# A change to a kernel

A Trainium2 kernel in raw Bass. Each change is traced through the code before it is run; then its result is given, and at the end why.

## The inputs

From the reference program:

~~~python
kernel_name = 'mk_early_fusion_d1_tok_img256_r4_9b449a'
~~~

The reference program's inputs, by name, type and shape:

~~~text
x: float32 [128, 64, 64, 1]
txt: float32 [128, 32, 64]
L0_tok_p_w: float32 [3, 32]
L0_tok_p_b: float32 [32]
L0_tok_fw1: float32 [4, 32, 32, 12, 12, 2]
L0_tok_fw2: float32 [4, 32, 32, 12, 12, 2]
L0_tok_w_w: float32 [4, 32, 32]
L0_tok_w_b: float32 [4, 32]
L0_tok_bn_g: float32 [4, 32]
L0_tok_bn_b: float32 [4, 32]
L0_tok_q_w: float32 [32, 1]
L0_tok_q_b: float32 [1]
L0_attn_E: float32 [64, 256]
L0_attn_Dx: float32 [256, 64]
L0_attn_Dy: float32 [256, 64]
L0_ffn_Wr: float32 [64, 8]
L0_ffn_W1s: float32 [64, 256]
L0_ffn_b1s: float32 [256]
L0_ffn_W2s: float32 [256, 64]
L0_ffn_b2s: float32 [64]
L0_ffn_W1p: float32 [8, 64, 256]
L0_ffn_b1p: float32 [8, 256]
L0_ffn_W2p: float32 [8, 256, 64]
L0_ffn_b2p: float32 [8, 64]
~~~

## The kernel

This version passes the check below. Parts that the changes do not touch are left out, as marked.

~~~python
from contextlib import ExitStack
import numpy as np
import concourse.bass as bass
from concourse import mybir
F32 = mybir.dt.float32
ALU = mybir.AluOpType
ACT = mybir.ActivationFunctionType
AX = mybir.AxisListType
P = 128
S = 64
C = 32
G = P // C
PX = S * S
M1 = M2 = 12
KX = 2 * M1
MODES = M1 * M2
HALF = MODES // 2
CH = 512
NCH = PX // CH
NB = 18
# ... lines 21 to 24 left out
ACC = DCZ + 2
def shape_constants():
# ... lines 27 to 33 left out
    row[:, 16:16 + M2] = -np.sin(ang * np.outer(y, ky))
    dfty = np.stack([np.tile(row[32 * t:32 * t + 32], (4, 1)) for t in range(2)], 1)
    wt = np.where(ky == 0, 1.0, 2.0)[:, None] / S
    cy, sy = wt * np.cos(ang * np.outer(ky, y)), -wt * np.sin(ang * np.outer(ky, y))
    inv = np.zeros((32, S))
    for j in range(2):
# ... lines 40 to 46 stand in the diff
    last_y[:, M2] = 0.0
    dftx = np.zeros((P, 2, 2, 64))
    for g in range(G):
        for s in range(2):
            for a2 in range(2):
                for r in range(4):
                    for b in range(4):
                        p, x = 32 * g + 16 * a2 + 4 * r + b, 16 * r + 4 * (2 * s + a2) + b
                        c, sn = np.cos(ang * x * kx), np.sin(ang * x * kx)
                        for k in range(2):
                            cols, part = slice(16 * k, 16 * k + M1), slice(M1 * k, M1 * k + M1)
                            im = slice(32 + 16 * k, 32 + 16 * k + M1)
                            dftx[p, s, 0, cols], dftx[p, s, 1, cols] = c[part], sn[part]
                            dftx[p, s, 0, im], dftx[p, s, 1, im] = -sn[part], c[part]
# ... lines 61 to 68 stand in the diff
        col = 16 * a + 4 * r + x % 4
        last_x[:, 0:KX, 0, col], last_x[:, 0:KX, 1, col] = c, sn
        last_x[:, KX:2 * KX, 0, col], last_x[:, KX:2 * KX, 1, col] = -sn, c
    last_px = np.zeros((G, C, 8, 32))
    for g in range(G):
# ... lines 74 to 91 left out
    out = {
        "dfty": dfty, "dftx": dftx, "idftx": idftx.reshape(P, 2, S), "idfty": idfty, "eye": np.eye(P),
        "last_x": last_x.reshape(P, 2, S), "last_y": last_y.reshape(P, S), "last_px": last_px.reshape(P, 8, 32), "last_sp": last_sp,
        "groupsum": np.tile(np.eye(C), (4, 4)), "wtab": wtab / PX, "grid_px": px, "grid_ft": ft.reshape(2, 2, 3, 2, HALF),
# ... lines 96 to 98 left out
def at_least(eng, sem, value):
    if isinstance(value, int) and value <= 0:
        return
    eng.wait_ge(sem, value)
def walk(eng, n, body, head=2):
# ... lines 104 to 118 left out
class Semaphores:
    def __init__(self, ctx, nc):
        def sem(name):
            return ctx.enter_context(nc.semaphore(name))
# ... lines 123 to 135 left out
        self.fy_done = sem("fy_done")
        self.a_ready = sem("a_ready")
        self.t2_done = sem("t2_done")
        self.a2_ready = sem("a2_ready")
        self.fx_done = sem("fx_done")
        self.sp_ready = sem("sp_ready")
# ... lines 142 to 151 left out
        self.ix_done = sem("ix_done")
        self.s_ready = sem("s_ready")
        self.tt_done = sem("tt_done")
        self.t_ready = sem("t_ready")
        self.um_done = sem("um_done")
        self.uo_ready = sem("uo_ready")
# ... lines 158 to 163 left out
        self.aggr = sem("aggr")
# ... lines 165 to 170 left out
        self.yo_zero = sem("yo_zero")
        self.yo_ready = sem("yo_ready")
        self.xm_a = sem("xm_a")
# ... lines 174 to 183 stand in the diff
        self.pj_done = sem("pj_done")
        self.pj_ready = sem("pj_ready")
        self.pj_ready_v = sem("pj_ready_v")
# ... lines 187 to 191 left out
        self.next_in = sem("next_in")
# ... lines 193 to 213 left out
    def __init__(self, eng, sem, base=0):
        self.eng, self.sem, self.base, self.n = eng, sem, base, 0
    def then(self, ins):
        self.n += 1
        ins.then_inc(self.sem, 1)
        self.eng.wait_ge(self.sem, self.base + self.n)
# ... lines 220 to 246 left out
def turn_weights(eng, done, K, piece, earlier=None):
    w, tmp, base = K["mixw"], K["mixtmp"], 3 * (piece if earlier is None else earlier)
    k, t = piece // PIECES, piece % PIECES
    rows = slice(64 * k + C, 64 * k + 2 * C)
# ... lines 251 to 259 left out
def load_weights(eng, done, K, fw, layer, block):
    k = block // 2
    src = fw[k][layer].rearrange("i o x y r -> i (o x y) r")
# ... lines 263 to 266 left out
def image_phase(nc, sems, K, images, isp, fw, d):
    s = sems
    size, folds = C * MODES // PIECES, 2 * C * MODES // CH
    with ExitStack() as ctx:
        px = ctx.enter_context(nc.sbuf_tensor("im_u", [P, PX], F32))
        vt = ctx.enter_context(nc.sbuf_tensor("im_vt", [P, G, 1024], F32))
        at = ctx.enter_context(nc.sbuf_tensor("im_at", [P, 2, C, 32], F32))
# ... lines 274 to 277 left out
        ps = ctx.enter_context(nc.psum_tensor("im_ps", [P, 2, 4, CH], F32))
        gram, wflat = K["gram"], K["mixw"][:, :, :].rearrange("p m r -> p (m r)")
        block = ctx.enter_context(nc.Block())
# ... lines 281 to 310 left out
        def _(act):
# ... lines 312 to 318 left out
            with nc.allow_non_contiguous_dma("lifting weights, 128 words a piece"):
                for tile in ("lift_mix", "lift_px", "lift_st"):
                    for q in range(4):
                        rows, col = slice(C * q, C * q + C), 0 if tile == "lift_st" else C * q
                        act.dma_start(K[tile][rows, col:col + 3], d["p_w"].rearrange("j c -> c j")).then_inc(s.const_in, 16)
                        act.dma_start(K[tile][rows, col + 3:col + 4], d["p_b"].rearrange("(c o) -> c o", o=1)).then_inc(s.const_in, 16)
            act.wait_ge(s.sp_ready, 3)
# ... lines 326 to 328 left out
            nc.scalar.activation(px[:, :], flat, ACT.Square, accum_out=gram[:, 0:1]).then_inc(s.act_step, 1)
            act.wait_ge(s.act_step, 1)
            nc.scalar.activation(px[:, :], flat, ACT.Identity, accum_out=gram[:, 3:4]).then_inc(s.act_step, 1)
            for n in range(folds):
                act.wait_ge(s.pw_done, n + 1)
                nc.scalar.copy(wflat[:, CH * n:CH * n + CH], ps[:, 0, n % 4, :]).then_inc(s.pw_ready, 1)
            act.wait_ge(s.sp_out1, 64)
        @block.vector
        def _(dve):
            def pieces(first, last):
                for piece in range(first, last):
                    turn_weights(dve, s.w_fix, K, piece)
# ... lines 341 to 346 stand in the diff
                    turn_pixels(nc, vt, px[:, :], half, pair).then_inc(s.vt_ready, 1)
            dve.wait_ge(s.w_in, 16)
            pieces(0, 4)
            dve.wait_ge(s.fy_done, 1)
            for q in range(2):
                turn_rows(nc, at, ps[:, 0], q).then_inc(s.a2_ready, 1)
            pieces(4, 6)
            dve.wait_ge(s.fx_done, 1)
            turn_modes(nc, sp, ps[:, 1]).then_inc(s.sp_ready, 1)
            dve.wait_ge(s.sp_ready, 1)
            for k in range(2):
                nc.vector.tensor_copy(spx[:, :, M1 * k:M1 * k + M1, :],
                                      sp[:, :, :, 16 * k:16 * k + M1].rearrange("p g k x -> p g x k")).then_inc(s.sp_ready, 1)
# ... lines 360 to 362 left out
            for q in range(2):
                at_least(dve, s.step, q)
                nc.vector.tensor_tensor_reduce(vt[:, :, :].rearrange("p g m -> p (g m)"), flat, mid[:, q, :], 1.0, 0.0,
                                               ALU.mult, ALU.add, gram[:, 1 + q:2 + q]).then_inc(s.step, 1)
        @block.tensor
        def _(pe):
# ... lines 369 to 371 left out
            transform_y(nc, K, ps[:, 0], vt).then_inc(s.fy_done, 1)
# ... lines 373 to 385 left out
    B = K["images"]
# ... lines 387 to 396 left out
def mix_parameters(eng, s, K, par, layer):
    for g in range(G):
        rows = slice(C * g, C * g + C)
        for name in ("w_b", "bn_g", "bn_b"):
            eng.dma_start(K[name][rows, :], par[name][layer].rearrange("(c o) -> c o", o=1)).then_inc(s.par_in, 16)
def channel_weights(eng, s, K, par, layer, slot, done):
# ... lines 403 to 408 stand in the diff
        act.wait_ge(s.const_in, 128 * 2)
        for p in range(NP):
            act.wait_ge((s.in_a, s.in_b)[p % 2], 64 * (p // 2 + 1))
            nc.scalar.copy(view[:, :, 1, :, PB * p:PB * p + PB], raw[:, p % 2, 1].rearrange("p b (x k) -> p k x b", k=6)).then_inc(s.xm_a, 1)
    act.wait_ge(s.s_ready, 1)
    acc, junk, yb = K["acc"], M["junk"], M["yb"]
    for n in range(NB):
# ... lines 416 to 422 left out
        nc.scalar.activation(junk[:, 0, lo:CH], yb[:, nb, 0, lo:CH], ACT.Square,
                             accum_out=acc[:, Y2 + 2 * n:Y2 + 2 * n + 1]).then_inc(s.ms_done, 1)
        if n == 0:
            nc.scalar.activation(junk[64:P, 0, 0:P], yb[64:P, 0, 0, 0:P], ACT.Square,
                                 accum_out=acc[64:P, Y2 + 2 * NB:Y2 + 2 * NB + 1]).then_inc(s.st_done, 1)
        at_least(act, s.ms_done, 2 * n)
        act.wait_ge(s.ev_v, n + 1)
        nc.scalar.activation(junk[:, 1, :], unit(K, n, 1), ACT.Square,
                             accum_out=acc[:, Y2 + 2 * n + 1:Y2 + 2 * n + 2]).then_inc(s.ms_done, 1)
def mix_vector(nc, dve, s, K, M, first, raw):
    ve = nc.vector
    B = K["images"]
    acc, dc, junk, zc, yb, zb, view = K["acc"], K["dc"], M["junk"], M["zc"], M["yb"], M["zb"], spectra(K)
    ve.memset(acc[:, :], 0.0).then_inc(s.s_ready, 1)
    if first:
# ... lines 438 to 441 left out
        ve.tensor_copy(K["pwbd"][:, :], zb[:, 0, 1, 0:P]).then_inc(s.pw_ready, 1)
        dve.wait_ge(s.pw_done, 2)
        ve.tensor_copy(K["pst"][:, :], zb[:, 1, 1, 0:4]).then_inc(s.pw_ready, 1)
        dve.wait_ge(s.const_in, 128 * 2)
# ... lines 446 to 451 stand in the diff
                                       1.0, 0.0, ALU.mult, ALU.add, acc[rows, at:at + 1])
    for n in range(NB):
        nb = n % 2
# ... lines 455 to 460 left out
        product(n, 0, slice(P if n == 0 else 0, CH), slice(0, P), YZ + 2 * n).then_inc(s.zt_done, 1)
        if n == 0:
            product(n, 0, slice(0, P), slice(64, P), YZ + 2 * NB).then_inc(s.step, 1)
            ve.tensor_copy(zc[:, :], zb[0:C, 0, 0, 0:P]).then_inc(s.step, 1)
            dve.wait_ge(s.step, 2)
            ve.tensor_tensor_reduce(dc[:, :], zc[:, :], zc[:, :], 1.0, 0.0, ALU.mult, ALU.add,
                                    acc[0:C, DCZ + first:DCZ + first + 1]).then_inc(s.step, 1)
            dve.wait_ge(s.step, 3)
            ve.tensor_tensor(dc[:, :], zc[:, :], unit(K, 0, 0)[0:C, 0:P], ALU.add).then_inc(s.step, 1)
# ... lines 470 to 473 left out
        product(n, 1, slice(0, CH), slice(0, P), YZ + 2 * n + 1).then_inc(s.zt_done, 1)
        if n == 4:
            dve.wait_ge(s.zt_done, 10)
            for x in range(1, M1):
                at = B * ((x - 1) % 4)
                if x > 4:
                    dve.wait_ge(s.step, x)
                ve.tensor_tensor_reduce(junk[0:64, 3, at:at + B], view[0:64, 0, 0, x], view[0:64, 0, 1, M1 - x], 1.0, 0.0,
                                        ALU.mult, ALU.add, acc[0:64, PAIR + x - 1:PAIR + x]).then_inc(s.step, 1)
def mix_tensor(nc, pe, s, K, M, first):
    yb, zb, wv, view = M["yb"], M["zb"], M["wv"], spectra(K)
    if first:
        pe.wait_ge(s.w_in, 64)
        nc.tensor.matmul(zb[:, 0, 1, 0:P], K["lift_px"][:, :], K["wbd"][:, 0, :], start=True, stop=True).then_inc(s.pw_done, 1)
        nc.tensor.matmul(zb[:, 1, 1, 0:4], K["wbd"][:, 0, :], K["lift_st"][:, :], start=True, stop=True).then_inc(s.pw_done, 1)
        pe.wait_ge(s.pw_ready, 2)
# ... lines 490 to 499 stand in the diff
        for j in range(2):
            for r in range(2):
                for k in range(2):
                    rows = slice(64 * k + C * r, 64 * k + C * r + C)
                    at = 64 * j + C * r
                    ins = nc.tensor.matmul(zb[at:at + C, nb, k, :], zw[rows, rows], unit(K, n, j)[rows], start=True, stop=True)
# ... lines 506 to 509 left out
        pe.nop(nofuse=True)
        for x4 in range(4):
            x = 4 * xq + x4
            for j in range(2):
                for r in range(2):
                    for k in range(2):
                        rows = slice(64 * k, 64 * k + 64)
                        at = 64 * j + C * r
# ... lines 518 to 524 stand in the diff
    c = Chain(dve, s.n_step)
    c.then(ve.tensor_tensor(w[:, :], K["acc"][:, :], K["wtab"][:, :], ALU.mult))
    c.then(ve.tensor_reduce(t[:, 0:1], w[:, :], AX.X, ALU.add))
    c.then(ve.bn_stats(st[:, 0:6], K["dc"][:, :]))
    c.then(ve.bn_aggr(st[:, 6:8], st[:, 0:6]))
    if first:
        gram, pst = K["gram"], K["pst"]
        c.then(ve.memset(ones[:, :], 1.0))
# ... lines 533 to 541 stand in the diff
    c.then(ve.tensor_copy(t[:, 2:2 + width], ps[:, 0:width]))
    if first:
        c.then(ve.tensor_tensor(t[:, 9:10], pst[:, 0:1], t[:, 5:6], ALU.mult))
# ... lines 545 to 558 left out
    dve.sem_inc(s.aggr, 1)
# ... lines 560 to 562 left out
    c.then(ve.scalar_tensor_tensor(out=t[:, 13:14], in0=t[:, 3:4], scalar=1.0 / PX, in1=K["w_b"][:, 0:1],
                                   op0=ALU.mult, op1=ALU.add))
    c.then(ve.tensor_tensor(t[:, 13:14], K["w_b"][:, 0:1], t[:, 13:14], ALU.subtract))
    c.then(ve.tensor_tensor(t[:, 13:14], t[:, 13:14], scale, ALU.mult))
    c.then(ve.tensor_tensor(bias, K["bn_b"][:, 0:1], t[:, 13:14], ALU.add))
    dve.sem_inc(s.aggr, 1)
def norm_tensor(nc, pe, s, K, first, t, st, ones, ps):
# ... lines 570 to 587 stand in the diff
    return bass.AP(flat.tensor, flat.offset, [list(flat.ap[0]), [KX * B, 6], [1, G], [B, 32]])
def turn_spectrum(nc, K, yt, i):
    return nc.vector.transpose(yt[:, :, :, :], modes_window(K, i))
def layer_phase(nc, sems, tag, K, V, n, images, isp, par, fw, layer, scale_bias, grid_ft):
    s = sems
    first = images is not None
    scale, bias = scale_bias
    with ExitStack() as ctx:
        v = ctx.enter_context(nc.sbuf_tensor(f"p_v{tag}", [P, 3, PX], F32))
# ... lines 597 to 603 stand in the diff
        n_t = ctx.enter_context(nc.sbuf_tensor(f"n_t{tag}", [P, 16], F32))
        n_s = ctx.enter_context(nc.sbuf_tensor(f"n_s{tag}", [C, 8], F32))
        n_1 = ctx.enter_context(nc.sbuf_tensor(f"n_1{tag}", [P, P if first else 1], F32))
        u_in, u_out = [s.u_in0, s.u_in1, s.u_in2], [s.u_out0, s.u_out1, s.u_out2]
        loads = 8 if first else 1
        view = spectra(K)
        M = mix_buffers(K, ps, vt[:, :, :].rearrange("p g m -> p (g m)"))
        raw, PB = None, K["images"] // NP
        if first:
            raw = v[:, 1:3].rearrange("p q m -> p (q m)")[:, 0:4 * PB * HALF].rearrange("p (q j b m) -> p q j b m", q=2, j=2, m=HALF)
        block = ctx.enter_context(nc.Block())
        @block.sync
        def _(eng):
            def load(i):
# ... lines 618 to 624 stand in the diff
                    for g in range(G):
                        eng.dma_start(v[C * g:C * g + 1, b].rearrange("o (a r m) -> o a r m", a=4, r=4), img[g:g + 1])\
                            .then_inc(u_in[b], 16)
# ... lines 628 to 630 left out
            def store(i, half):
                b = i % 3
                eng.wait_ge(s.uo_ready, 4 * i + 2 * half + 2)
                for a in range(4):
                    rows, cols = slice(C * a, C * a + C), slice(CH * half, CH * half + CH)
                    eng.dma_start(V[i].rearrange("(g c) (a m) -> a c g m", g=G, a=4)[a][:, :, cols],
                                  v[rows, b].rearrange("p (g m) -> p g m", g=G)[:, :, cols]).then_inc(u_out[b], 16)
            if first:
                channel_weights(eng, s, K, par, layer, 0, s.w_in)
                eng.wait_ge(s.s_ready, 3)
                for q in range(2):
                    for k in range(2):
                        for ri in range(2):
                            at = 64 * k + C * ri + 1
                            for j in range(2):
                                eng.dma_start(raw[at:at + 3, q, j], grid_ft[k, ri, :, j].rearrange("p (o m) -> p o m", o=1)
                                              .broadcast_to([3, PB, HALF])).then_inc(s.const_in, 16)
                for p in range(NP):
# ... lines 649 to 651 left out
                    for k in range(2):
                        for ri in range(2):
                            at = 64 * k + C * ri
                            eng.dma_start(raw[at:at + 1, p % 2], isp[k, ri:ri + 1, :, PB * p:PB * p + PB])\
                                .then_inc((s.in_a, s.in_b)[p % 2], 16)
                mix_parameters(eng, s, K, par, layer)
                load(0)
                eng.wait_ge(s.xm_v, NP)
                eng.wait_ge(s.xm_a, NP)
# ... lines 661 to 666 stand in the diff
                channel_weights(eng, s, K, par, layer, 0, s.w_in)
            eng.wait_ge(s.zed_done, NB)
            channel_weights(eng, s, K, par, layer + 1, 1, s.next_in)
            eng.wait_ge(s.mix_done, NB)
            for i in range(n):
                if i < 4:
                    load_weights(eng, s.mixw_in, K, fw, layer + 1, i)
                store(i, 0)
# ... lines 675 to 680 stand in the diff
        def _(pool):
            for i in range(n):
                pool.wait_ge(s.sp_ready, i + 1)
                for j in range(2):
                    for k in range(2):
                        nc.gpsimd.tensor_copy(view[64 * k:64 * k + 64, :, j, :, G * i:G * i + G],
# ... lines 687 to 692 left out
                    for piece in range(2 * (i - 3), 2 * (i - 3) + 2):
                        turn_weights(pool, s.w_fix, K, piece)
        @block.scalar
# ... lines 696 to 723 stand in the diff
            def spectrum_turn(i):
# ... lines 725 to 748 stand in the diff
            spectrum_turn(0)
# ... lines 750 to 831 stand in the diff
                transform_x(nc, K, ps[:, e], at).then_inc(s.fx_done, 1)
            mix_tensor(nc, pe, s, K, M, first)
            pe.wait_ge(s.ms_done, 2 * NB)
            pe.wait_ge(s.zt_done, 2 * NB)
            spectrum(0, 0)
# ... lines 837 to 866 stand in the diff
    NV = 9
    scale, bias = scale_bias
    with ExitStack() as ctx:
        def sb(name, shape):
            return ctx.enter_context(nc.sbuf_tensor("l_" + name, shape, F32))
        n_w, n_t, n_s, n_1 = sb("nw", [P, ACC]), sb("nt", [P, 16]), sb("ns", [C, 8]), sb("n1", [P, 1])
        w_sp, qs = sb("wsp", [P, C]), sb("qs", [P, 4])
        own, scratch = sb("v", [P, 4, PX]), sb("j", [P, 4 * CH + P])
        ps = ctx.enter_context(nc.psum_tensor("l_ps", [P, 8, CH], F32))
        M = mix_buffers(K, ps[:, :, :].rearrange("p (e b) c -> p e b c", e=2), scratch)
# ... lines 877 to 886 left out
        def lines(k):
            x = 4 * (k % 3)
            return pj.rearrange("p (x h b) -> p x h b", x=M1, h=3)[:, x:x + 4, k // 3]
        block = ctx.enter_context(nc.Block())
        @block.gpsimd
        def _(pool):
            nc.gpsimd.memset(L["ones"][:, :], 1.0).then_inc(s.yo_zero, 1)
        @block.sync
# ... lines 895 to 900 stand in the diff
            for name in ("last_x", "last_y", "last_px", "last_sp"):
                eng.dma_start(L[name][:], d[name]).then_inc(s.const_in, 16)
            eng.dma_start(L["qb"][:, 0:1], d["q_b"].rearrange("(a o) -> a o", o=1).broadcast_to([P, 1])).then_inc(s.const_in, 16)
            for a in range(4):
                eng.dma_start(L["q4"][C * a:C * a + C, :], d["q_w"]).then_inc(s.const_in, 16)
            with nc.allow_non_contiguous_dma("the last channel weights, turned"):
                for g in range(G):
                    eng.dma_start(L["wt"][:, g, :], d["w_w"][layer].rearrange("c o -> o c")).then_inc(s.const_in, 16)
# ... lines 909 to 922 left out
        def _(act):
            mix_scalar(nc, act, s, K, M, False, None)
            act.wait_ge(s.aggr, 2)
# ... lines 926 to 935 left out
            src = project.rearrange("k (j r) x m -> k j r x m", j=2)
            for j in range(2):
                for r in range(2):
                    for k in range(2):
                        at = 64 * j + KX * r + M1 * k
                        act.dma_start(sj[at:at + M1, :], src[k, j, r]).then_inc(s.pj_in, 16)
# ... lines 942 to 948 left out
            src = spread.rearrange("(t a x) (k m) -> a t k x m", t=2, a=4, k=M2)
            for a in range(4):
                for t in range(2):
                    at = 32 * a + M2 * t
                    act.dma_start(sy[at:at + M2, :].rearrange("p (x m) -> p x m", x=16), src[a, t]).then_inc(s.lx_in, 16)
            for k in range(0, 8, 2):
                act.wait_ge(s.sum_done, k + 1)
                nc.scalar.activation(hb[:, CH * k:CH * k + CH], ps[:, k, :], ACT.Identity, bias=qs[:, 3:4]).then_inc(s.hq_ready, 1)
        @block.vector
        def _(dve):
            ve = nc.vector
            mix_vector(nc, dve, s, K, M, False, None)
# ... lines 961 to 967 stand in the diff
            dve.wait_ge(s.wq_ready, 2)
            ve.tensor_scalar(w_sp[:, :], L["last_sp"][:, :], qs[:, 0:1], None, ALU.mult).then_inc(s.wq_ready, 1)
            dve.wait_ge(s.wq_done, 2)
            ve.tensor_copy(qs[:, 2:3], ps[:, 7, 0:1]).then_inc(s.wq_ready, 1)
            ve.tensor_tensor(qs[:, 3:4], ps[:, 7, 1:2], L["qb"][:, :], ALU.add).then_inc(s.wq_ready, 1)
# ... lines 973 to 975 left out
            for k in range(1, 9, 2):
                dve.wait_ge(s.pj_done, k + 1)
                ve.tensor_copy(lines(k), ps[:, k % 7, :].rearrange("p (x b) -> p x b", b=B)).then_inc(s.pj_ready_v, 1)
# ... lines 979 to 986 left out
        def _(pe):
# ... lines 988 to 993 left out
            nc.tensor.matmul(ps[:, 7, 1:2], L["ones"][:, :], qs[0:C, 1:2], start=True, stop=True).then_inc(s.wq_done, 1)
# ... lines 995 to 1014 left out
            def products(k):
                m = k // 4
                for bank in range(8):
                    for e in range(2):
                        t = order[k + e] // 8
                        ins = nc.tensor.matmul(ps[C * t:C * t + C, bank, :], w_px[:, m, :],
                                               v[(k + e) % NV][:, CH * bank:CH * bank + CH], start=(m == 0), stop=(m == 7),
                                               skip_group_check=True)
# ... lines 1023 to 1026 left out
            def spectra_rows():
                pe.wait_ge(s.lx_in, 128)
                pe.nop(nofuse=True)
                for r in range(4):
                    for b in range(4):
                        for a in range(4):
                            rows, at = slice(32 * a, 32 * a + 2 * M2), B * (4 * r + b)
# ... lines 1034 to 1045 left out
def operator(nc, ctx, sems, d, h_img):
    B = d["x"].shape[0]
    n = B // G
    layers = d["w_w"].shape[0]
    def sb(name, shape, c=ctx):
        return c.enter_context(nc.sbuf_tensor("k_" + name, shape, F32))
    K = {
# ... lines 1053 to 1059 stand in the diff
        K[name] = sb(name, list(d[name].shape))
    K["grid_px"] = d["grid_px"]
    sb_t = sb("scale_bias", [P, 2])
    scale_bias = (sb_t[:, 0:1], sb_t[:, 1:2])
    V = nc.dram_tensor("field", (n, P, PX), F32).ap()
    isp = nc.dram_tensor("image_spectrum", (2, 2, 2, B, HALF), F32).ap()
    project = nc.dram_tensor("projected_spectrum", (2, 4, M1, 6 * B), F32).ap()
    spread = nc.dram_tensor("projected_rows", (P, 12 * B), F32).ap()
    par = {"w_w": d["w_w"], "w_b": d["w_b"], "bn_g": d["bn_g"], "bn_b": d["bn_b"]}
# ... lines 1069 to 1072 left out
        K[name] = sb(name, shape)
# ... lines 1074 to 1092 left out
    ve = nc.vector
    me, se, mo, so = (st[:, :, j] for j in (1, 2, 4, 5))
# ... lines 1095 to 1098 left out
    chain.then(ve.scalar_tensor_tensor(out=w[:, 1], in0=w[:, 1], scalar=0.25, in1=w[:, 1], op0=ALU.mult, op1=ALU.mult))
# ... lines 1100 to 1106 left out
    T, B, D = h.shape
# ... lines 1108 to 1114 left out
        ps = ctx.enter_context(nc.psum_tensor("t_ps", [P, 6, P], F32))
        block = ctx.enter_context(nc.Block())
# ... lines 1117 to 1135 left out
                nc.tensor.transpose(ps[:, q, :], raw[:, q].rearrange("p h d -> p (h d)"), W["eye"][:, :])
            for q in range(2):
                nc.tensor.transpose(ps[0:D, 2 + q, :], rawy[:, q, :], W["eye"][:, :])
            for q in range(2):
                ins = nc.tensor.transpose(ps[:, 4 + q, 0:D], rawe[:, q, :], W["eye"][0:D, 0:D])
# ... lines 1141 to 1187 left out
def update_phase(nc, sems, W, usum):
    s = sems
    T, B, D = W["e"].shape
    n, CT = B // 8, 4 * T
    with ExitStack() as ctx:
# ... lines 1193 to 1197 left out
        block = ctx.enter_context(nc.Block())
# ... lines 1199 to 1203 left out
        def _(pe):
            def turned(i):
                at_least(pe, s.vt_ready, i - 1)
                pe.nop(nofuse=True)
                for r in range(4):
                    at = 8 * i + 2 * r
# ... lines 1210 to 1223 left out
            def sums(i):
# ... lines 1225 to 1228 left out
                for q in range(2):
                    for h in range(2):
                        at = 32 * (2 * (i % 2) + h)
                        ins = nc.tensor.matmul(image_pairs(pr[at:at + 32, i // 2 % 2, 0:CT]), W["ones"][:, :], tokens_of(i, h, q),
                                               start=(q == 0), stop=(q == 1))
# ... lines 1234 to 1269 left out
        def _(eng):
            eng.wait_ge(s.sp_ready, n // 2)
            rows = usum.rearrange("(j c r h) t -> c h j r t", c=2, r=4, h=2)
            for c in range(2):
                for h in range(2):
                    at = 32 * (2 * c + h)
# ... lines 1276 to 1279 left out
    B, T = usum.shape
# ... lines 1281 to 1285 left out
        block = ctx.enter_context(nc.Block())
# ... lines 1287 to 1320 left out
def attention_phase(nc, sems, W, h_img, txt, coef, le_dram, e2t_dram):
    s = sems
    T, B, D = W["e"].shape
    NB = 8
# ... lines 1325 to 1327 left out
    with ExitStack() as ctx:
        def sb(name, shape):
            return ctx.enter_context(nc.sbuf_tensor("at_" + name, shape, F32))
# ... lines 1331 to 1341 left out
        st = sb("st", [T, 3 * NB, 6])
# ... lines 1343 to 1350 left out
        block = ctx.enter_context(nc.Block())
# ... lines 1352 to 1505 left out
                        ins = nc.tensor.transpose(ps_t[q][0:D, T * b:T * b + T], src[:, 4 * q + b, :], W["eye"][0:T, 0:T])
# ... lines 1507 to 1572 left out
def gate_phase(nc, sems, W, d, gates):
    s = sems
    T, B, D = W["e"].shape
    E = 8
    with ExitStack() as ctx:
        def sb(name, shape):
            return ctx.enter_context(nc.sbuf_tensor("g_" + name, shape, F32))
        p, q, first, tmp = (sb(x, [T, B, E]) for x in ("p", "q", "first", "tmp"))
# ... lines 1581 to 1589 left out
        block = ctx.enter_context(nc.Block())
# ... lines 1591 to 1670 left out
def expert_phase(nc, sems, W, d, out, e2t_dram, gates):
    s = sems
    T, B, D = W["e"].shape
    E, NB = 8, 4
# ... lines 1675 to 1677 left out
    with ExitStack() as ctx:
        def sb(name, shape, dt=F32):
            return ctx.enter_context(nc.sbuf_tensor("x_" + name, shape, dt))
        w1 = sb("w1", [P, E + 1, F])
        w2 = sb("w2", [P, E + 1, 2, D])
        b1 = sb("b1", [P, E + 1, 2])
# ... lines 1684 to 1686 left out
        total = sb("total", [P, CT])
# ... lines 1688 to 1693 left out
        block = ctx.enter_context(nc.Block())
# ... lines 1695 to 1769 left out
        def _(pe):
# ... lines 1771 to 1780 left out
            def outputs(i, par, e):
# ... lines 1782 to 1786 left out
                for half in range(2):
                    ins = nc.tensor.matmul(ps_e[par][D * half:D * half + D, 0:CT], w2[:, e, half, :],
                                           ht[:, (2 * e + half) % 6, :], start=(e == 0), stop=(e == E),
                                           skip_group_check=True)
# ... lines 1791 to 1816 left out
def tokens(nc, ctx, sems, d, h_img, out):
    B, L, D = d["txt"].shape
    T = S + L
    def sb(name, shape, c=ctx):
        return c.enter_context(nc.sbuf_tensor("w_" + name, shape, F32))
# ... lines 1822 to 1832 left out
            eng.dma_start(W["eye"][:, :], d["eye"]).then_inc(sems.const_in, 16)
# ... lines 1834 to 1852 left out
    B = d["x"].shape[0]
# ... lines 1854 to 1868 left out
    B, L, D = inputs["txt"].shape
# ... lines 1870 to 1879 left out
~~~

## The check

Each version is built for the chip and then run in the instruction-level simulator with its race detector on. The run must end, and the outputs must be finite and agree with the reference within bounds. A version can fail by a data race, a semaphore race, a deadlock, NaN or inf, wrong values, a read of memory that it has not written, or a refusal by the build. The simulator fills memory that was never written with NaN and refuses most reads of bytes that still belong to an earlier tile.

## Change 1, to the kernel above

~~~diff
--- before.py
+++ after.py
@@ -40,7 +40,7 @@
         inv[16 * j:16 * j + 6] = cy[6 * j:6 * j + 6]
         inv[16 * j + 6:16 * j + 12] = sy[6 * j:6 * j + 6]
     inv[6] = 0.0
-    idfty = np.tile(np.kron(np.eye(2), inv), (2, 1))
+    idfty = np.tile(inv, (4, 1))
     last_y = np.zeros((4, 32, S))
     turned = [6 * j + 2 * h + e for j in range(2) for e in range(2) for h in range(3)]
     last_y[:, 0:M2], last_y[:, M2:2 * M2] = cy[turned], sy[turned]
@@ -61,8 +61,8 @@
     idftx = np.zeros((2, 2, 32, 2, S))
     last_x = np.zeros((2, 64, 2, S))
     for x in range(S):
-        r, a, b1, b0 = x // 16, x // 4 % 4, x // 2 % 2, x % 2
-        col = 32 * b0 + 16 * b1 + 4 * r + a
+        r, a = x // 16, x // 4 % 4
+        col = 16 * r + 4 * (x % 4) + a
         c, sn = np.cos(ang * x * kx) / S, np.sin(ang * x * kx) / S
         idftx[:, 0, 0:KX, 0, col], idftx[:, 0, 0:KX, 1, col] = c, sn
         idftx[:, 1, 0:KX, 0, col], idftx[:, 1, 0:KX, 1, col] = -sn, c
@@ -174,10 +174,13 @@
         self.xm_v = sem("xm_v")
         self.ev_a = sem("ev_a")
         self.ev_v = sem("ev_v")
-        self.sq_done = sem("sq_done")
         self.zt_done = sem("zt_done")
         self.zed_done = sem("zed_done")
-        self.zq_done = sem("zq_done")
+        self.gm_done = sem("gm_done")
+        self.gm_ready = sem("gm_ready")
+        self.wall_in = sem("wall_in")
+        self.gw_done = sem("gw_done")
+        self.gw_ready = sem("gw_ready")
         self.yt_ready = sem("yt_ready")
         self.pw_done = sem("pw_done")
         self.pw_ready = sem("pw_ready")
@@ -341,6 +344,7 @@
             for t in ("lift_mix", "lift_px", "wbd"):
                 nc.vector.memset(K[t][:], 0.0).then_inc(s.yo_zero, 1)
             nc.vector.memset(K["xm"][:, 2 * HALF * K["images"]:], 0.0).then_inc(s.aggr, 1)
+            nc.vector.memset(K["one"][:, :], 1.0).then_inc(s.aggr, 1)
             dve.wait_ge(s.u_in0, 16 * 16)
             for half in range(2):
                 for pair in range(2):
@@ -403,6 +407,10 @@
     for g in range(G):
         rows = slice(C * g, C * g + C)
         eng.dma_start(K["wbd"][rows, slot, rows], par["w_w"][layer]).then_inc(done, 16)
+def dense_weights(eng, s, K, par, layer):
+    for q in range(4):
+        src = par["w_w"][layer].rearrange("c (o d) -> c o d", o=1).broadcast_to([C, G, C])
+        eng.dma_start(K["wall"][C * q:C * q + C, :].rearrange("p (o d) -> p o d", o=G), src).then_inc(s.wall_in, 16)
 def mix_scalar(nc, act, s, K, M, first, raw):
     if first:
         view, PB = spectra(K), K["images"] // NP
@@ -446,6 +454,9 @@
         for p in range(NP):
             dve.wait_ge((s.in_a, s.in_b)[p % 2], 64 * (p // 2 + 1))
             ve.tensor_copy(view[:, :, 0, :, PB * p:PB * p + PB], raw[:, p % 2, 0].rearrange("p b (x k) -> p k x b", k=6)).then_inc(s.xm_v, 1)
+    else:
+        dve.wait_ge(s.gw_done, 1)
+        ve.tensor_tensor(K["gw"][:, :], zb[0:C, 1, 1, 0:P], K["wall"][0:C, :], ALU.mult).then_inc(s.gw_ready, 1)
     dve.wait_ge(s.s_ready, 1)
     def product(n, k, cols, rows, at):
         return ve.tensor_tensor_reduce(junk[rows, 2 + k, cols], zb[rows, n % 2, k, cols], unit(K, n, k)[rows, cols],
@@ -490,10 +501,15 @@
         pe.wait_ge(s.xm_v, NP)
         pe.wait_ge(s.xm_a, NP)
         pe.nop(nofuse=True)
+    else:
+        pe.wait_ge(s.wall_in, 64)
+        nc.tensor.matmul(zb[0:C, 1, 1, 0:P], K["gacc"][:, :], K["wall"][:, :], start=True, stop=True).then_inc(s.gw_done, 1)
     zw = K["pwbd"][:, :] if first else K["wbd"][:, 1, :]
     for n in range(NB):
         k6, xq, nb = n // 3, n % 3, n % 2
         at_least(pe, s.zt_done, 2 * (n - 1))
+        if n == 1 and not first:
+            pe.wait_ge(s.gw_ready, 1)
         if n == 2:
             pe.wait_ge(s.step, 4)
         pe.nop(nofuse=True)
@@ -518,7 +534,7 @@
                         ins = nc.tensor.matmul(yb[at:at + C, nb, k, P * x4:P * x4 + P], wv[rows, x, 6 * j + k6, r],
                                                view[rows, k6, j, x, :], start=True, stop=True)
         ins.then_inc(s.mix_done, 1)
-def norm_vector(nc, dve, s, K, B, n, first, scale_bias, w, t, st, ones, ps):
+def norm_vector(nc, dve, s, K, B, first, scale_bias, w, t, st, ones, ps):
     ve = nc.vector
     scale, bias = scale_bias
     inv = 1.0 / (B * PX)
@@ -533,9 +549,6 @@
         c.then(ve.tensor_tensor(t[:, 1:2], gram[:, 3:4], gram[:, 3:4], ALU.mult))
         c.then(ve.scalar_tensor_tensor(out=gram[:, 0:1], in0=t[:, 1:2], scalar=-1.0 / PX, in1=gram[:, 0:1],
                                        op0=ALU.mult, op1=ALU.add))
-    else:
-        c.then(ve.tensor_reduce(t[:, 1:2], K["zs"][:, 0:4 * n], AX.X, ALU.add))
-        c.then(ve.tensor_tensor(t[:, 0:1], t[:, 0:1], t[:, 1:2], ALU.add))
     dve.sem_inc(s.aggr, 1)
     dve.wait_ge(s.pe_step, 1)
     width = 6 if first else 3
@@ -570,18 +583,37 @@
     pe.wait_ge(s.aggr, 1)
     if first:
         nc.tensor.matmul(ps[:, 3:6], ones[:, :], K["gram"][:, 0:3], start=True, stop=True)
-    nc.tensor.matmul(ps[:, 0:1], K["groupsum"][:, :], t[:, 0:1], start=True, stop=True)
+    else:
+        pe.wait_ge(s.gw_ready, 1)
+        nc.tensor.matmul(ps[:, 0:1], K["gw"][:, :], K["one"][:, :], start=True, stop=False)
+    nc.tensor.matmul(ps[:, 0:1], K["groupsum"][:, :], t[:, 0:1], start=first, stop=True)
     nc.tensor.matmul(ps[:, 1:3], K["groupsum"][0:C, :], st[:, 6:8], start=True, stop=True).then_inc(s.pe_step, 1)
-def inverse_x(nc, K, ps, yt, q):
+def inverse_x(nc, K, ps, yt, s):
     for t in range(2):
-        for h in range(2):
-            for j in range(2):
+        for j in range(2):
+            for g in range(G):
                 rows = slice(64 * j, 64 * j + 64)
-                ins = nc.tensor.matmul(ps[64 * h:64 * h + 64, 2 * q + j, 192 * t:192 * t + 192], K["idftx"][rows, t, :],
-                                       yt[rows, :, 2 * q + h, :], start=True, stop=True)
+                ins = nc.tensor.matmul(ps[C * g:C * g + C, 2 * s + j, 192 * t:192 * t + 192], K["idftx"][rows, t, C * s:C * s + C],
+                                       yt[rows, :, g, :], start=True, stop=True)
     return ins
-def turn_inverse(nc, st, ps, q):
-    return nc.vector.transpose(st[:, q].rearrange("p x c -> p c x"), ps[:, 2 * q:2 * q + 2, :].rearrange("p j (m c) -> p c j m", c=C))
+def turn_inverse(nc, st, ps, s):
+    return nc.vector.transpose(st[:, s].rearrange("p h c x -> p c h x"),
+                               ps[:, 2 * s:2 * s + 2, :].rearrange("p j (m c) -> p c j m", c=C))
+def inverse_y(nc, K, ps, st, half):
+    for d in range(2):
+        for b in range(4):
+            for a1 in range(2):
+                for g in range(G):
+                    rows, col = slice(C * g, C * g + C), 256 * d + S * b
+                    lines = st[rows, half, 8 * d + 2 * b + a1].rearrange("p c x -> p x c")
+                    ins = nc.tensor.matmul(ps[64 * a1:64 * a1 + 64, g, col:col + S], lines, K["idfty"][rows, :],
+                                           start=False, stop=True, skip_group_check=True)
+    return ins
+def gram_product(nc, ps, vt):
+    for k in range(P):
+        block = vt[:, k // 32, C * (k % 32):C * (k % 32) + C]
+        ins = nc.tensor.matmul(ps[C * (k % 4):C * (k % 4) + C, :], block, block, start=(k < 4), stop=(k >= P - 4))
+    return ins
 def modes_window(K, i):
     B = K["images"]
     flat = K["xm"][:, G * i:G * i + 1]
@@ -597,7 +629,7 @@
         vt = ctx.enter_context(nc.sbuf_tensor(f"p_vt{tag}", [P, G, 1024], F32))
         at = ctx.enter_context(nc.sbuf_tensor(f"p_at{tag}", [P, 2, C, 32], F32))
         sp = ctx.enter_context(nc.sbuf_tensor(f"p_sp{tag}", [P, G, 6, 32], F32))
-        st = ctx.enter_context(nc.sbuf_tensor(f"p_t{tag}", [P, 2, 32, C], F32))
+        st = ctx.enter_context(nc.sbuf_tensor(f"p_t{tag}", [P, 2, 16, C, 2], F32))
         yt = ctx.enter_context(nc.sbuf_tensor(f"p_yt{tag}", [P, 6, G, C], F32))
         ps = ctx.enter_context(nc.psum_tensor(f"p_ps{tag}", [P, 2, 4, CH], F32))
         n_w = ctx.enter_context(nc.sbuf_tensor(f"n_w{tag}", [P, ACC], F32))
@@ -618,7 +650,6 @@
                 b = i % 3
                 if i >= 3:
                     eng.wait_ge(u_out[b], 128 * (i // 3))
-                    eng.wait_ge(s.zq_done, 4 * (i - 2))
                     eng.wait_ge(s.vt_ready, 4 * (i - 2))
                 if first:
                     img = images.rearrange("(n g) (r a b) y -> n g a r (b y)", g=G, r=4, a=4)[i]
@@ -661,6 +692,7 @@
                 load(1)
                 load(2)
             else:
+                dense_weights(eng, s, K, par, layer)
                 for i in range(3):
                     load(i)
                 mix_parameters(eng, s, K, par, layer)
@@ -675,6 +707,7 @@
                 if 3 <= i + 2 < n:
                     load(i + 2)
                 store(i, 1)
+            eng.wait_ge(s.next_in, 64)
             for b in range(3):
                 eng.wait_ge(u_out[b], 128 * len(range(b, n, 3)))
         @block.gpsimd
@@ -696,28 +729,17 @@
         def _(act):
             def evict(i, e, half):
                 field = v[:, i % 3].rearrange("p (g m) -> p g m", g=G)
+                act.wait_ge(s.um_done, 2 * i + half + 1)
                 for q in range(2):
-                    act.wait_ge(s.um_done, 4 * i + 2 * half + q + 1)
                     nc.scalar.activation(field[:, 2 * q:2 * q + 2, CH * half:CH * half + CH], ps[:, e, 2 * q:2 * q + 2, :], ACT.Relu,
                                          bias=bias, scale=scale).then_inc(s.uo_ready, 1)
-            def squares(i, e, half):
-                for q in range(2):
-                    act.wait_ge(s.zq_done, 4 * i + 2 * half + q + 1)
-                    at = 4 * i + 2 * half + q
-                    nc.scalar.activation(ps[:, e, 2 * q:2 * q + 2, :], ps[:, e, 2 * q:2 * q + 2, :], ACT.Square,
-                                         accum_out=K["zs"][:, at:at + 1]).then_inc(s.sq_done, 1)
             mix_scalar(nc, act, s, K, M, first, raw)
             act.wait_ge(s.aggr, 2)
             nc.scalar.activation(n_t[:, 11:12], n_t[:, 8:9], ACT.Sqrt).then_inc(s.act_step, 1)
             act.wait_ge(s.aggr, 3)
-            evict(0, 0, 0)
             for i in range(n):
-                e = i % 2
-                evict(i, e, 1)
-                if i + 1 < n:
-                    evict(i + 1, 1 - e, 0)
-                squares(i, 1 - e, 0)
-                squares(i, e, 1)
+                evict(i, i % 2, 0)
+                evict(i, 1 - i % 2, 1)
         @block.vector
         def _(dve):
             ve = nc.vector
@@ -725,24 +747,33 @@
                 at_least(dve, s.ix_done, 2 * i)
                 turn_spectrum(nc, K, yt, i).then_inc(s.yt_ready, 1)
             def inverse_turn(i, e):
-                for q in range(2):
-                    dve.wait_ge(s.ix_done, 2 * i + q + 1)
-                    at_least(dve, s.um_done, 4 * i)
-                    turn_inverse(nc, st, ps[:, e], q).then_inc(s.t_ready, 1)
+                for half in range(2):
+                    dve.wait_ge(s.ix_done, 2 * i + half + 1)
+                    if i >= 1:
+                        dve.wait_ge(s.um_done, 2 * (i - 1) + half + 1)
+                    turn_inverse(nc, st, ps[:, e], half).then_inc(s.t_ready, 1)
             def rows_turn(i, e):
                 dve.wait_ge(s.fy_done, i + 1)
                 at_least(dve, s.fx_done, i)
                 for q in range(2):
                     turn_rows(nc, at, ps[:, e], q).then_inc(s.a2_ready, 1)
             def pixels_turn(i, half):
+                at_least(dve, s.fy_done, i)
+                at_least(dve, s.gm_done, i)
                 for pair in range(2):
                     dve.wait_ge(s.uo_ready, 4 * i + 2 * half + pair + 1)
-                    at_least(dve, s.fy_done, i)
                     turn_pixels(nc, vt, v[:, i % 3], half, pair).then_inc(s.vt_ready, 1)
             def modes_turn(i, e):
                 dve.wait_ge(s.fx_done, i + 1)
                 at_least(dve, s.sx_done, 4 * i)
                 turn_modes(nc, sp, ps[:, e]).then_inc(s.sp_ready, 1)
+            def gram_sum(i, e):
+                moments, total = ps[:, e, 0, 256:256 + C], K["gacc"][:, :]
+                if i == 0:
+                    ve.tensor_copy(total, moments).then_inc(s.gm_ready, 1)
+                else:
+                    dve.wait_ge(s.gm_ready, i)
+                    ve.tensor_tensor(total, total, moments, ALU.add).then_inc(s.gm_ready, 1)
             mix_vector(nc, dve, s, K, M, first, raw)
             dve.wait_ge(s.ev_a, NB)
             dve.wait_ge(s.ev_v, NB)
@@ -750,82 +781,58 @@
             dve.wait_ge(s.zt_done, 2 * NB)
             dve.wait_ge(s.ms_done, 2 * NB)
             dve.wait_ge(s.par_in, 16 * 12)
-            norm_vector(nc, dve, s, K, G * n, n, first, scale_bias, n_w, n_t, n_s, n_1, ps[:, 1, 0])
+            norm_vector(nc, dve, s, K, G * n, first, scale_bias, n_w, n_t, n_s, n_1, ps[:, 1, 0])
             inverse_turn(0, 0)
-            spectrum_turn(1)
-            for i in range(n):
+            for i in range(n + 1):
                 e = i % 2
                 if i >= 1:
                     pixels_turn(i - 1, 1)
                 if i + 1 < n:
-                    inverse_turn(i + 1, 1 - e)
+                    spectrum_turn(i + 1)
                 if i >= 1:
                     rows_turn(i - 1, e)
-                pixels_turn(i, 0)
+                if i + 1 < n:
+                    inverse_turn(i + 1, 1 - e)
+                if i < n:
+                    pixels_turn(i, 0)
                 if i >= 1:
                     modes_turn(i - 1, e)
-                if i + 2 < n:
-                    spectrum_turn(i + 2)
-            pixels_turn(n - 1, 1)
-            rows_turn(n - 1, 0)
-            modes_turn(n - 1, 0)
+                    gram_sum(i - 1, e)
         @block.tensor
         def _(pe):
             depth, weights = (4, K["pwbd"][:, :]) if first else (C, K["wbd"][:, 0, :])
             def pixels(i, e, half):
                 b = i % 3
+                pe.wait_ge(s.t_ready, 2 * i + 2)
                 if half == 0:
                     pe.wait_ge(u_in[b], 16 * loads * (i // 3 + 1))
-                for g in range(G):
-                    if half == 0:
-                        pe.wait_ge(s.t_ready, 2 * i + g // 2 + 1)
-                    elif i == 0:
-                        pe.wait_ge(s.uo_ready, g // 2 + 1)
-                    else:
-                        pe.wait_ge(s.sq_done, 4 * (i - 1) + g // 2 + 1)
-                    if g == 0:
-                        pe.nop(nofuse=True)
-                    for a in range(4):
+                else:
+                    at_least(pe, s.sp_ready, i - 1)
+                    at_least(pe, s.gm_ready, i - 1)
+                pe.nop(nofuse=True)
+                for a in range(4):
+                    for g in range(G):
                         rows, col = slice(C * g, C * g + depth), 1024 * a + CH * half
                         nc.tensor.matmul(ps[C * a:C * a + C, e, g, :], weights[rows, C * g:C * g + C], v[rows, b, col:col + CH],
                                          start=True, stop=False, skip_group_check=True)
-                for q in range(2):
-                    for d in range(2):
-                        for b1 in range(2):
-                            for h in range(2):
-                                x = 16 * b1 + 4 * (2 * half + d)
-                                rows, col = slice(64 * h, 64 * h + 64), 256 * d + 128 * b1
-                                lines = st[rows, q, x:x + 4, :].rearrange("p a c -> p (a c)")
-                                ins = nc.tensor.matmul(ps[:, e, 2 * q + h, col:col + 128], lines, K["idfty"][rows, :],
-                                                       start=False, stop=True, skip_group_check=True)
-                    ins.then_inc(s.um_done, 1)
-            def channels(i, e, half):
-                for a in range(4):
-                    if half == 1:
-                        pe.wait_ge(s.uo_ready, 4 * i + 2 + a // 2 + 1)
-                    elif i + 1 < n:
-                        pe.wait_ge(s.uo_ready, 4 * (i + 1) + a // 2 + 1)
-                    else:
-                        pe.wait_ge(s.sq_done, 4 * (i - 1) + 2 + a // 2 + 1)
-                    if a == 0:
-                        pe.nop(nofuse=True)
-                    for g in range(G):
-                        rows, col = slice(C * a, C * a + C), 1024 * g + CH * half
-                        ins = nc.tensor.matmul(ps[C * g:C * g + C, e, a, :], K["wbd"][rows, 1, rows], v[rows, i % 3, col:col + CH],
-                                               start=True, stop=True)
-                    if a % 2 == 1:
-                        ins.then_inc(s.zq_done, 1)
+                inverse_y(nc, K, ps[:, e], st, half).then_inc(s.um_done, 1)
             def spectrum(i, e):
                 pe.wait_ge(s.yt_ready, i + 1)
-                for q in range(2):
-                    if i >= 2:
-                        pe.wait_ge(s.sq_done, 4 * (i - 2) + 2 + q + 1)
+                for half in range(2):
+                    if i >= 1:
+                        pe.wait_ge(s.uo_ready, 4 * (i - 1) + 2 + half + 1)
                     pe.nop(nofuse=True)
-                    inverse_x(nc, K, ps[:, e], yt, q).then_inc(s.ix_done, 1)
+                    inverse_x(nc, K, ps[:, e], yt, half).then_inc(s.ix_done, 1)
             def y_product(i, e):
                 pe.wait_ge(s.vt_ready, 4 * i + 4)
+                if i + 1 < n:
+                    pe.wait_ge(s.uo_ready, 4 * (i + 1) + 2)
                 pe.nop(nofuse=True)
                 transform_y(nc, K, ps[:, e], vt).then_inc(s.fy_done, 1)
+            def moments(i, e):
+                pe.wait_ge(s.a2_ready, 2 * i + 1)
+                pe.nop(nofuse=True)
+                gram_product(nc, ps[:, e, 0, 256:256 + C], vt).then_inc(s.gm_done, 1)
             def x_product(i, e):
                 pe.wait_ge(s.a2_ready, 2 * i + 2)
                 pe.nop(nofuse=True)
@@ -837,30 +844,18 @@
             norm_tensor(nc, pe, s, K, first, n_t, n_s, n_1, ps[:, 1, 0])
             if not first:
                 pe.wait_ge(s.w_in, 64)
-            pixels(0, 0, 0)
-            pe.wait_ge(s.aggr, 2)
-            pe.wait_ge(s.next_in, 64)
-            for i in range(n):
+            for i in range(n + 1):
                 e = i % 2
+                if i < n:
+                    pixels(i, e, 0)
+                    pixels(i, 1 - e, 1)
                 if i >= 1:
-                    at_least(pe, s.sp_ready, i - 1)
-                    channels(i - 1, 1 - e, 1)
-                pixels(i, e, 1)
+                    y_product(i - 1, e)
                 if i + 1 < n:
                     spectrum(i + 1, 1 - e)
                 if i >= 1:
-                    pe.wait_ge(s.uo_ready, 4 * i + 4)
-                    y_product(i - 1, e)
-                if i + 1 < n:
-                    pixels(i + 1, 1 - e, 0)
-                if i >= 1:
+                    moments(i - 1, e)
                     x_product(i - 1, e)
-                channels(i, 1 - e, 0)
-            pe.wait_ge(s.sp_ready, n - 1)
-            channels(n - 1, 1, 1)
-            pe.wait_ge(s.sq_done, 4 * (n - 1) + 2)
-            y_product(n - 1, 0)
-            x_product(n - 1, 0)
 def last_phase(nc, sems, K, L, V, n, par, layer, scale_bias, d, h_img, project, spread):
     s = sems
     B = G * n
@@ -895,6 +890,7 @@
         def _(eng):
             def load(k):
                 eng.dma_start(v[k % NV], V[order[k]]).then_inc(arrived(k)[0], 16)
+            dense_weights(eng, s, K, par, layer)
             for k in range(4):
                 load(k)
             mix_parameters(eng, s, K, par, layer)
@@ -961,7 +957,7 @@
             dve.wait_ge(s.zt_done, 2 * NB)
             dve.wait_ge(s.ms_done, 2 * NB)
             dve.wait_ge(s.par_in, 16 * 12)
-            norm_vector(nc, dve, s, K, B, n, False, scale_bias, n_w, n_t, n_s, n_1, ps[:, 0, :])
+            norm_vector(nc, dve, s, K, B, False, scale_bias, n_w, n_t, n_s, n_1, ps[:, 0, :])
             dve.wait_ge(s.const_in, 16 * 13)
             ve.tensor_tensor(qs[:, 0:1], scale, L["q4"][:, :], ALU.mult).then_inc(s.wq_ready, 1)
             ve.tensor_tensor(qs[:, 1:2], bias, L["q4"][:, :], ALU.mult).then_inc(s.wq_ready, 1)
@@ -1053,7 +1049,8 @@
         "mixw": sb("mixw", [P, C * MODES, 2]), "mixtmp": sb("mixtmp", [P, C * MODES // PIECES]), "xm": sb("xm", [P, (2 * HALF + 8) * B]), "images": B,
         "wbd": sb("wbd", [P, 2, P]), "pwbd": sb("pwbd", [P, P]), "pst": sb("pst", [P, 4]), "gram": sb("gram", [P, 4]),
         "w_b": sb("w_b", [P, 1]), "bn_g": sb("bn_g", [P, 1]), "bn_b": sb("bn_b", [P, 1]),
-        "acc": sb("acc", [P, ACC]), "dc": sb("dc", [C, P]), "zs": sb("zs", [P, 4 * n]),
+        "acc": sb("acc", [P, ACC]), "dc": sb("dc", [C, P]),
+        "gacc": sb("gacc", [P, C]), "wall": sb("wall", [P, P]), "gw": sb("gw", [C, P]), "one": sb("one", [C, 1]),
     }
     names = ("dfty", "dftx", "idftx", "idfty", "groupsum", "wtab", "grid_sq")
     for name in names:
~~~

### Trace

1. The hunks in order.
 - `idfty` becomes `np.tile(inv, (4, 1))`, [128, 64]. The `idftx` column becomes `16*r + 4*(x%4) + a`.
 - Semaphores: `sq_done` and `zq_done` go; `gm_done`, `gm_ready`, `wall_in`, `gw_done`, `gw_ready` come.
 - Image phase: a memset of `K["one"]` is added on `aggr`.
 - `dense_weights` fills `K["wall"]`. `mix_vector` and `mix_tensor` form `K["gw"]` through `zb[0:C,1,1,0:P]`.
 - `norm_vector` loses the `zs` sum; `norm_tensor` adds a `gw` matmul.
 - `inverse_x`, `turn_inverse`, `inverse_y`, `gram_product` and the shape of `st` change.
 - Sync: the `zq_done` wait goes, `dense_weights` comes, `next_in` is awaited at the end.
 - Scalar, Vector and Tensor loops are reordered; `channels` and `squares` go.
 - Last phase: `dense_weights` and the shorter `norm_vector` call. Allocation: `zs` out; `gacc`, `wall`, `gw`, `one` in.

2. Inverse transform indices. The image load gives x = 16r + 4a + b, with r = 2*half + d. The new column is 32*half + 16d + 4b + a. `inverse_x` takes columns `C*s:C*s+C`, so local x is 16d + 4b + a. `st` splits it as h = 8d + 2b + a1 and a low bit, with a = 2*a1 + bit. `inverse_y` reads `st[rows, half, 8 * d + 2 * b + a1]`, turned to (bit, c): 64 columns landing on partitions 64*a1 + 32*bit + c, which is C*a + c. The output column 256d + 64b + y matches the pixel layout. Indices agree.

3. Rows of `st`. The PSUM column is 192t + 32k + c, so m = 6t + k, and the transpose puts 16j + m on partition 32g + 16j + m. `inv` has cosines at 16j and sines at 16j+6, repeated per quadrant. Entries m = 12..15 come from columns 384..511, which `inverse_x` does not write. Could they be NaN? For image 1, `pixels(0,1,1)` filled all 512 columns of those banks; for image 0, the mixing buffers came before. They meet zero rows of `inv`. No new NaN is seen.

4. PSUM half e, i = 0. `pixels(0,0,0)` waits `t_ready` 2. Norm results sat in `ps[:,1,0]`, and the removed `aggr` wait used to guard them. `inverse_turn(0,0)` follows `norm_vector`, whose chain waited for its PSUM copy, so `t_ready` 2 covers `pixels(0,1,1)`.

5. i = 1: e = 1. `pixels(1,1,0)` waits `t_ready` 4, so `inverse_turn(1,1)` has read that half. `pixels(1,0,1)` writes half 0 with `at_least` values of 0. Is `evict(0,0,0)` done? `spectrum(1,1)`, earlier on the same queue, waited `uo_ready` 3 and 4; yes. `y_product(0,1)` writes half 1 and waits `uo_ready` 4*1+2 = 6, the eviction of `pixels(1,1,0)`.

6. Middle i. `pixels(i,1-e,1)` reuses the half holding image i-2's forward work; it waits `sp_ready` i-1 and `gm_ready` i-1, after `modes_turn` and `gram_sum` of i-2. `spectrum(i+1,1-e)` half s writes banks 2s, 2s+1 after `uo_ready` 4i+2+s+1, the eviction of exactly those banks. At i = n, `y_product(n-1,e)` waits `vt_ready` 4n, which follows the last `uo_ready`. Every reuse is ordered.

7. Deadlock check at i. Vector: `pixels_turn(i-1,1)` needs evictions of i-1; `spectrum_turn(i+1)` needs `ix_done` 2i+2 from Tensor iteration i-1; `rows_turn(i-1)` needs `y_product`, whose needs are `vt_ready` 4i and `uo_ready` 4i+2, neither behind it. `inverse_turn(i+1)` needs `spectrum(i+1)`, which needs `yt_ready` i+2, already issued. `pixels_turn(i,0)` needs `gm_done` i, and `moments(i-1)` needs `a2_ready` 2i-1 from `rows_turn`, already issued. No cycle.

8. Gram place: `ps[:, e, 0, 256:288]`, written after `a2_ready` 2i+1, only the first `turn_rows`. Does the second still read bank 0? `turn_rows` and `transform_y` are left out. `dftx` places x as s and a2 with a = 2s + a2, and `at` holds 1024 words per s, two banks; this fits q = 0 taking banks 0 and 1. The printed lines show no contradiction. `x_product` later sets start in bank 0; the Trainium skill's PSUM page says that clears the bits, not the data, and the moments are then complete. Spectral output is 6*32 = 192 wide per image, below column 256.

9. Gram operands: `vt` blocks [128, 32] are both stationary and moving, 128 blocks for 4*4096 pixels, in four quadrants k%4. Starts are k < 4, one per quadrant. The Trainium skill's PSUM page makes the zero region bank by quadrant, so these open groups do not clear one another. Whether the group check also goes by quadrant is not shown. `gram_sum` follows `modes_turn`, whose `fx_done` comes after `moments` on Tensor, where matmuls complete in order by the TensorE page. `pixels_turn` waits `gm_done` before rewriting `vt`.

10. `gw`: `gacc` as stationary [128, 32] against `wall` [128, 128] sums the four partial Grams, as `wall` repeats the weights on each quadrant. Multiplying by `wall[0:C]` and contracting with `one` gives wᵀGw per output channel. The old `zs` was summed over groups by `groupsum`; the new term joins after it, with `start=True, stop=False` then `start=first`. Scale is a raw sum in both cases. `gacc` comes from the previous phase, `one` from the image phase, `wall` under `wall_in` 64 = 4*16.

11. Bank of `zb[..1,1..]`: n = 0 uses nb = 0; n = 1 waits `gw_ready`. Vector reads after `gw_done`. In the same phase `gacc` is overwritten only after the mixing. Closed.

12. Sync. Load i ≥ 3 waits `u_out` and `vt_ready` 4(i-2), the turned field of i-3; Tensor reads of that buffer ended before its eviction. The removed `channels` was the only in-phase reader that `zq_done` protected. `wbd` slot 1 is awaited by the final `next_in` 64, before the next phase reads it. `evict` writes columns of one half only, and `um_done` follows every read of that half; `inverse_turn` waits 2(i-1)+half+1 before rewriting `st[:,half]`.

13. Space: +128 +512 +512 +4 bytes, less 256 for `idfty` and 16n for `zs`; growth is under 1 KiB and the total cannot be formed.

14. No fault was reached. The riskiest new access is the Gram write into bank 0 beside the second `turn_rows`; `pe.wait_ge(s.a2_ready, 2 * i + 1)` closes it if the unseen split is by bank pairs, as `dftx` indicates. The forecast is a pass, with some doubt left on unseen turns and the group check.

Verdict before the run: it passes the check (chance of passing: 75 in 100).

### Result

The version was refused by the build.

~~~text
AssertionError: matmul: the stationary operand (lhsT) lowers to [[2048, 32], [1, 2], [2, 32]], which must be a [K, M] pattern with exactly one free dimension (got 3 dims including the partition dim); slice or rearrange lhsT so its free dims merge (the compiler back end: "RHS AP can only have one free dimension")
  line 801, in layer_phase: @block.tensor
  line 850, in _: pixels(i, e, 0)
  line 818, in pixels: inverse_y(nc, K, ps[:, e], st, half).then_inc(s.um_done, 1)
  line 609, in inverse_y: ins = nc.tensor.matmul(ps[64 * a1:64 * a1 + 64, g, col:col + S], lines, K["idfty"][rows, :],
~~~

## Trying a fix

The build refuses the stationary operand `lines` of `inverse_y`: it lowers to `[[2048, 32], [1, 2], [2, 32]]`, a partition dim and two free dims where one is allowed. The change gave `st` the shape `[P, 2, 16, C, 2]`, so a partition holds 2048 words and the low bit of x lies innermost. `rearrange("p c x -> p x c")` then asks for bit at step 1 and c at step 2, which cannot merge. The matmul needs 64 words at one step in the order (bit, c), since output partition 64*a1 + 32*bit + c must hold. Storing x outside c supplies that; swapping the order in `lines` alone would misplace channels. Local x is 16*d + 4*b + 2*a1 + bit, so two neighbouring x rows are contiguous. The other printed new stationary operands, `block`, `gacc`, `gw` and the `idftx` slice, have one free dim.

~~~diff
--- before.py
+++ after.py
@@ -598,5 +598,5 @@
     return ins
 def turn_inverse(nc, st, ps, s):
-    return nc.vector.transpose(st[:, s].rearrange("p h c x -> p c h x"),
+    return nc.vector.transpose(st[:, s].rearrange("p x c -> p c x"),
                                ps[:, 2 * s:2 * s + 2, :].rearrange("p j (m c) -> p c j m", c=C))
 def inverse_y(nc, K, ps, st, half):
@@ -606,5 +606,6 @@
                 for g in range(G):
                     rows, col = slice(C * g, C * g + C), 256 * d + S * b
-                    lines = st[rows, half, 8 * d + 2 * b + a1].rearrange("p c x -> p x c")
+                    x = 16 * d + 4 * b + 2 * a1
+                    lines = st[rows, half, x:x + 2, :].rearrange("p x c -> p (x c)")
                     ins = nc.tensor.matmul(ps[64 * a1:64 * a1 + 64, g, col:col + S], lines, K["idfty"][rows, :],
                                            start=False, stop=True, skip_group_check=True)
@@ -630,5 +631,5 @@
         at = ctx.enter_context(nc.sbuf_tensor(f"p_at{tag}", [P, 2, C, 32], F32))
         sp = ctx.enter_context(nc.sbuf_tensor(f"p_sp{tag}", [P, G, 6, 32], F32))
-        st = ctx.enter_context(nc.sbuf_tensor(f"p_t{tag}", [P, 2, 16, C, 2], F32))
+        st = ctx.enter_context(nc.sbuf_tensor(f"p_t{tag}", [P, 2, 32, C], F32))
         yt = ctx.enter_context(nc.sbuf_tensor(f"p_yt{tag}", [P, 6, G, C], F32))
         ps = ctx.enter_context(nc.psum_tensor(f"p_ps{tag}", [P, 2, 4, CH], F32))
~~~

`lines` becomes one run of 64 words, and the transpose writes the same (c, x) order that the version before the change wrote. The size of `st` stays at 2048 words a partition, and no semaphore count moves. What remains is what the refusal hid: the four open groups of `gram_product` in one bank, the moments written beside the second `turn_rows`, and the left-out turns. These keep a pass likely but not certain. Chance of passing: 76 in 100.

The patched version passed the check.

The run confirms the cause: with `lines` one contiguous run, the version builds and passes; it was not run on a chip. The patch cures the fault for the check. It changes only the storage order inside `st` and the views that write and read it, and gives up no overlap. The risks named in the forecast did not show in this run, but no run tested those hunks alone.

## Why change 1 failed

The deciding rule comes from the message: a stationary operand is a [K, M] pattern with one free dimension. Two free dims with counts above 1 merge into one only where the outer step equals the inner step times the inner count. In the new view of `st` the outer step is 1 and the inner product is 2·32 = 64, so they stay two. Before the change the operand was `st[rows, q, x:x + 4, :]`, four neighbouring x rows of 32 words, where 32 = 1·32 holds and the dims merge.

On a chip. The build refuses this version, so no program exists and nothing reaches a chip.

On a chip. The build refuses this version, so no program exists and nothing reaches a chip.

The trace in hindsight. Step 2 missed the fault. It treated `st[rows, half, 8 * d + 2 * b + a1]`, "turned to (bit, c)", as 64 columns, checked where they land, and closed with "Indices agree." The indices do agree, but the step took a rearranged view for a legal stationary operand without writing its steps. The removed code was a cue: its `lines` used `rearrange("p a c -> p (a c)")`, which groups the free dims into one, while the new view leaves two ungrouped.

Step 14 forecast a pass, and the build refused the version. It named the Gram write in bank 0 as riskiest, with doubt left on the group check; the patched version keeps both as they were, and it passed.

To carry over. When a change alters the layout of a tile used as a matmul's stationary operand, or the view taken of it, write the operand's [step, count] list, drop free dims of count 1, and check that the rest merge into one: each outer step must equal the inner step times the inner count.
